# A change to a kernel

A Trainium2 kernel in raw Bass. Each change is traced through the code before it is run; then its result is given, and at the end why.

## The inputs

From the reference program:

~~~python
kernel_name = 'mk_conv_preact_d2_conv_nchw256_r4_df77d2'
~~~

The reference program's inputs, by name, type and shape:

~~~text
x: float32 [8, 64, 16, 16]
L0_conv_in_proj_w: float32 [324, 64]
L0_conv_conv_w: float32 [128, 4]
L0_conv_conv_b: float32 [128]
L0_conv_dt_bias: float32 [4]
L0_conv_A_log: float32 [4]
L0_conv_D: float32 [4]
L0_conv_norm_w: float32 [64]
L0_conv_out_proj_w: float32 [64, 128]
L0_conv_se_w1: float32 [16, 64]
L0_conv_se_b1: float32 [16]
L0_conv_se_w2: float32 [64, 16]
L0_conv_se_b2: float32 [64]
L1_conv_bn1_g: float32 [64]
L1_conv_bn1_b: float32 [64]
L1_conv_bn1_m: float32 [64]
L1_conv_bn1_v: float32 [64]
L1_conv_conv1_w: float32 [64, 64, 3, 3]
L1_conv_bn2_g: float32 [64]
L1_conv_bn2_b: float32 [64]
L1_conv_bn2_m: float32 [64]
L1_conv_bn2_v: float32 [64]
L1_conv_conv2_w: float32 [64, 64, 3, 3]
L1_conv_threshold: float32 [1]
~~~

## The kernel

This version passes the check below. Parts that the changes do not touch are left out, as marked.

~~~python
from contextlib import ExitStack
import numpy as np
import concourse.bass as bass
from concourse import mybir
ALU = mybir.AluOpType
ACT = mybir.ActivationFunctionType
AX = mybir.AxisListType
F32 = mybir.dt.float32
BF16 = mybir.dt.bfloat16
P = 128
BATCH, CH, SIDE = 8, 64, 16
TOK = SIDE * SIDE
HALF_B = BATCH // 2
COLS = HALF_B * TOK
BANK = 512
HEADS, HDIM, NST, TAPS = 4, 16, 32, 4
CHUNK = 64
TILES = BATCH * TOK // P
IH = TILES * HEADS
PSIDE = SIDE + 2
W33 = 9 * CH
PARTS = 3
GRP = 16
GROUPS = IH // GRP
SELK = 2 * PARTS * GRP
# ... lines 26 to 40 left out
K_ID, K_HALF, K_ROW, K_DELTA, K_SEL = 0, 128, 320, 384, 448
K_N = 480
L_1, L_2, L_3, L_N = 0, 64, 96, 128
A_XS, A_B, A_C, A_Z, A_DT = 0, 64, 96, 128, 192
A_TAP = 128
A_N = 208
B_Z0, B_X0, B_O1, B_O2, B_F1, B_F2 = 0, 64, 128, 192, 256, 288
B_N = 416
UP = TAPS - 1 + TOK
def build(nc, x, wa, cw, wb, vec, cst, c1n, c1t, c2t, out):
    with ExitStack() as ctx:
        def sb(name, shape, dt=F32):
            return ctx.enter_context(nc.sbuf_tensor(name, shape, dt))
        def sem(name):
            return ctx.enter_context(nc.semaphore(name))
        x_sb = sb("x_sb", [P, HALF_B, TOK])
        wa_sb = sb("wa_sb", [P, A_N])
        wb_sb = sb("wb_sb", [P, B_N])
# ... lines 59 to 63 left out
        ident = cs[:, K_ID:K_ID + P]
        pair = vc[:, V_PAIR:V_PAIR + P]
        half_ones = cs[:, K_HALF:K_HALF + P]
        one_row = cs[0:1, K_HALF:K_HALF + CH]
# ... lines 68 to 78 left out
        xc = sb("xc", [P, HALF_B, TOK])
        bc = sb("bc", [P, 2, TOK])
        csilu = sb("csilu", [P, 2, TOK])
        dtx = sb("dtx", [P, IH])
        dta = sb("dta", [P, IH])
        dtb = sb("dtb", [P, IH])
        dtz = sb("dtz", [P, IH])
        dtp = sb("dtp", [P, IH])
        dt = sb("dt", [P, IH])
        aexp = sb("aexp", [P, HEADS])
        dam = sb("dam", [P, P])
        rem = sb("rem", [P, IH])
        damp = sb("damp", [P, GROUPS, 2, PARTS, GRP], BF16)
        rsel = sb("rsel", [P, CHUNK], BF16)
        sel = sb("sel", [SELK, GRP, P], BF16)
        rows3 = sb("rows3", [SELK, GROUPS, CHUNK], BF16)
        onesq = sb("onesq", [P, P])
        upto = sb("upto", [P, P])
# ... lines 97 to 110 stand in the diff
        zbf = sb("zbf", [P, BANK], BF16)
        sz = sb("sz", [P, COLS])
        sg0 = sb("sg0", [P, COLS])
        g0 = sb("g0", [P, COLS])
        lxb = sb("lxb", [P, COLS])
        dtw = sb("dtw", [P, IH, HDIM])
        yd = sb("yd", [P, COLS])
        ydx = sb("ydx", [P, COLS])
        y1 = sb("y1", [P, COLS])
        yg = sb("yg", [P, COLS])
        ysq = sb("ysq", [P, COLS])
        r0 = sb("r0", [P, TILES])
        rt = sb("rt", [P, TILES])
# ... lines 124 to 155 left out
        aw = sb("aw", [P, 2])
        mxs = sb("mxs", [1, CH])
        mxr = sb("mxr", [1, 1])
        sc = sb("sc", [P, 64])
# ... lines 160 to 168 stand in the diff
        ld_w1n, ld_w1t, ld_w2t = (sem(n) for n in ("ld_w1n", "ld_w1t", "ld_w2t"))
        st_out = sem("st_out")
        dve_step, pool_step = sem("dve_step"), sem("pool_step")
        zero_bf, zero_dam, zero_xdz, zero_conv, zero_eps, masks_ready = (
            sem(n) for n in ("zero_bf", "zero_dam", "zero_xdz", "zero_conv", "zero_eps", "masks_ready"))
        sel_ready, delta_ready = sem("sel_ready"), sem("delta_ready")
        mv_ready, msq_ready, gm_ready, var_ready, rstd_ready, nbias_ready, u_dve, u_act = (
            sem(n) for n in ("mv_ready", "msq_ready", "gm_ready", "var_ready", "rstd_ready", "nbias_ready", "u_dve", "u_act"))
        ones_ready, cw_ready, tap_ready, zero_u = (sem(n) for n in ("ones_ready", "cw_ready", "tap_ready", "zero_u"))
        xs_proj, b_proj, c_proj, dt_proj, z_proj, z0_proj, x0_proj = (
            sem(n) for n in ("xs_proj", "b_proj", "c_proj", "dt_proj", "z_proj", "z0_proj", "x0_proj"))
# ... lines 180 to 190 stand in the diff
            sem(n) for n in ("xt_ready", "bt_ready", "bt_sb", "xd_ready", "x2_ready"))
        s_ready, h_ready, yi_ready, ya_ready = (sem(n) for n in ("s_ready", "h_ready", "yi_ready", "ya_ready"))
        yg_ready, ysq_ready, ssq_ready, r0_ready, rr_ready, rr_wide, yn_ready, o_ready = (
            sem(n) for n in ("yg_ready", "ysq_ready", "ssq_ready", "r0_ready", "rr_ready", "rr_wide", "yn_ready", "o_ready"))
        osum_ready, osq_ready, oxs_ready, mom_ready = (
            sem(n) for n in ("osum_ready", "osq_ready", "oxs_ready", "mom_ready"))
        s4_ready, f1_ready, f1_sb, f2_ready, sg_ready, x1_ready = (
            sem(n) for n in ("s4_ready", "f1_ready", "f1_sb", "f2_ready", "sg_ready", "x1_ready"))
        onep_ready, res_ready, relu1, h1_ready, conv1, relu2, h2_ready, conv2, o_done = (
            sem(n) for n in ("onep_ready", "res_ready", "relu1", "h1_ready", "conv1", "relu2", "h2_ready", "conv2", "o_done"))
        a4_ready, aw_ready, mxr_ready, norm_ready, hard_ready, w_mm, w_copy, w_pool, w_act = (sem(n) for n in ("a4_ready", "aw_ready", "mxr_ready", "norm_ready", "hard_ready", "w_mm", "w_copy", "w_pool", "w_act"))
        std_ready, w_norm, w_int, wq_ready, bn_ready, norm_w_ready, abs_sum, act_sum, w_stats, bn1_ready = (
            sem(n) for n in ("std_ready", "w_norm", "w_int", "wq_ready", "bn_ready", "norm_w_ready", "abs_sum", "act_sum", "w_stats", "bn1_ready"))
        block = ctx.enter_context(nc.Block())
# ... lines 205 to 210 stand in the diff
        def _(sp):
            sp.dma_start(x_sb[:, 0:2, :], x[:, 0:2, :]).then_inc(ld_x0, 16)
            sp.dma_start(vc[:, :], vec).then_inc(ld_vec, 16)
            sp.dma_start(wa_sb[:, :], wa).then_inc(ld_wa, 16)
# ... lines 215 to 223 left out
        def _(pe):
            mul = nc.tensor.matmul
            def pair_stats(bank, col, turn):
# ... lines 227 to 230 left out
                mul(o[:, :, 1], pair, msq[:, :], start=False, stop=True).then_inc(gm_ready, 1)
            def keep_warm(count, bank=WARM):
                for _ in range(count):
                    mul(ps[:, bank, :], zbf[:, 0:P], zbf[:, :], start=True, stop=True)
# ... lines 235 to 240 left out
            mul(ps[:, CWB, :], onesq[0:1, :], cw_sb[:, :], start=True, stop=True).then_inc(cw_ready, 1)
            keep_warm(6)
            pe.wait_ge(ld_wa, 16)
            for j in range(2):
                for b in range(2):
# ... lines 246 to 249 left out
                    for k in range(2):
                        col = HEADS * tile(j, b, k)
                        at = TAPS - 1 + P * k
                        last = mul(ps[:, DTB, col:col + 8], u[:, 2 * j + b, at:at + P], wa_sb[:, A_DT + 8 * j:A_DT + 8 * j + 8],
# ... lines 254 to 261 stand in the diff
                for k in range(TAPS):
                    for h, j, p in halves:
                        for b in range(2):
                            q = 32 * (2 * p + b)
                            last = mul(ps[q:q + 32, BC[j], bank_col:bank_col + TOK], wtap[half(h), k, at:at + 32],
                                       u[half(h), 2 * j + b, k:k + TOK], start=(k == 0), stop=(k == TAPS - 1),
                                       tile_position=(CH * h, q))
                return last
            def x_projection(k):
                for h, j, p in halves:
                    last = mul(ps[half(p), XS[j], :], wtap[half(h), k, A_XS:A_XS + CH], u[half(h), 2 * j:2 * j + 2, k:k + TOK],
                               start=(k == 0), stop=(k == TAPS - 1), tile_position=(CH * h, CH * p))
# ... lines 274 to 280 left out
            mul(ps[:, STAT, 0:1], pair, aw[:, 0:1], start=True, stop=True).then_inc(w_mm, 1)
# ... lines 282 to 292 left out
            mul(pairs[:, 1], half_ones[:, 0:1].broadcast_to([P, P]), by_k[:, :, 1, :], start=False, stop=True).then_inc(sums_ready, 1)
            pe.wait_ge(dt_wide, 1)
            for j in range(2):
                for t in range(4):
                    at = HEADS * (8 * j + 2 * t)
                    last = mul(ps[:, LXB[j], P * t:P * t + P], dtw[:, at:at + 8, :].rearrange("p i d -> p (i d)"), upto[:, :],
                               start=True, stop=True)
                last.then_inc(prefix_sums, 1)
            pe.wait_ge(lx_ready, 1)
            pe.wait_ge(parts_ready, 2)
            pe.wait_ge(sel_ready, 2)
            for g in range(GROUPS):
# ... lines 305 to 334 stand in the diff
                    last = mul(ps[half(p), bank[j], :], at[half(h), :], u[half(h), 2 * j:2 * j + 2, TAPS - 1:UP], start=True, stop=True,
                               tile_position=(CH * h, CH * p))
                last.then_inc(done, 1)
            pe.wait_ge(lxb_ready, 2)
            pe.wait_ge(rows_sb, 1)
            spread_rows(0)
            spread_rows(1)
            x_projection(1)
            spread_rows(2)
            x_projection(2)
            spread_rows(3)
# ... lines 346 to 353 stand in the diff
            gate(ZB, wb_sb[:, B_Z0:B_Z0 + CH], z0_proj)
# ... lines 355 to 388 stand in the diff
                    o = ps[32 * q:32 * q + 32, HB, :].rearrange("p (c j e) -> p c j e", j=2, e=CH)[:, :, j, :]
                    for c in (0, 2):
                        k = c // 2
# ... lines 392 to 413 stand in the diff
                    for b in range(2):
                        q = 2 * p + b
                        s = slice(32 * q, 32 * q + 32)
                        for c in range(1, 4):
                            col = CHUNK * (4 * j + c)
                            last = mul(ps[half(p), YI[b], col:col + CHUNK], hc[s, c - 1, j, :],
                                       csilu[s, j, CHUNK * c:CHUNK * c + CHUNK], start=True, stop=True, tile_position=(32 * q, 64 * p))
                last.then_inc(yi_ready, 1)
            def gated_share(j):
                for b in range(2):
                    for p in range(2):
                        h = p ^ j
                        at = BANK * j + TOK * b
                        mul(ps[half(h), PO[2 * j + b], 0:TOK], wb_sb[half(p), B_O1:B_O1 + CH], g0[half(p), at:at + TOK],
                            start=True, stop=False, tile_position=(CH * p, CH * h))
            def squares(j):
# ... lines 430 to 432 left out
                for t in range(4):
                    at = slice(BANK * j + P * t, BANK * j + P * t + P)
                    last = mul(ps[:, SSQ[j], 2 * t:2 * t + 2], ysq[:, at], cs[:, K_HALF + CH * j:K_HALF + CH * j + P:CH], start=False, stop=(t == 3))
                last.then_inc(ssq_ready, 1)
            def widen(j, b):
                for k in range(2):
                    for p in range(2):
                        i = tile(j, b, k, p ^ j)
                        last = mul(ps[half(p), RB[j][b], P * k:P * k + P], rr[:, i:i + 1].broadcast_to([P, CH]), ident, start=True, stop=True)
                last.then_inc(rr_wide, 1)
            def project(j, b):
                pe.wait_ge(yn_ready, 2 * j + b + 1)
                for p in range(2):
                    h = p ^ j
                    at = BANK * j + TOK * b
                    last = mul(ps[half(h), PO[2 * j + b], 0:TOK], wo2[half(p), :], yn[half(p), at:at + TOK],
                               start=False, stop=True, tile_position=(CH * p, CH * h))
                last.then_inc(o_ready, 1)
            def out_sums(j):
                for p in range(2):
                    h = p ^ j
                    mul(ps[half(h), OSUM[j], 16:18], wb_sb[half(p), B_O1:B_O1 + CH], g0s[half(p), 2 * j:2 * j + 2],
                        start=True, stop=False, tile_position=(CH * p, CH * h))
# ... lines 456 to 478 stand in the diff
            widen(0, 1)
            pe.wait_ge(norm_w_ready, 1)
            project(0, 0)
# ... lines 482 to 492 left out
            mul(ps[0:32, SE[1], 0:4], wb_sb[:, B_F1:B_F1 + 32], s4[:, :], start=True, stop=True).then_inc(f1_ready, 1)
# ... lines 494 to 497 left out
            mul(ps[:, SE[1], 4:8], wb_sb[0:32, B_F2:B_F2 + P], f1[:, :], start=True, stop=True).then_inc(f2_ready, 1)
            keep_warm(4, CONV[0])
            pe.wait_ge(mom_ready, 4)
            mul(sums2, pair, mom[:, :, :], start=False, stop=True).then_inc(gm_ready, 1)
            keep_warm(16, CONV[0])
            def conv(turn, wk, src):
                for tap in range(9):
                    dy, dx = divmod(tap, 3)
                    for far in range(2):
                        b = turn + 2 * far
                        for row in (0, CH):
                            col = CH - row if far else row
                            last = mul(ps[col:col + CH, CONV[turn] + far, 0:TOK], wk[row:row + CH, tap, :],
                                       src[row:row + CH, b, dy:dy + SIDE, dx:dx + SIDE], start=(tap == 0), stop=(tap == 8),
                                       tile_position=(row, col))
# ... lines 513 to 522 left out
        def _(act):
            go = nc.scalar.activation
# ... lines 525 to 548 left out
            go(dtb[:, :], dta[:, :], ACT.Exp).then_inc(dt_exp, 1)
            act.wait_ge(w_stats, 1)
            act.wait_ge(ld_w2t, 16)
            go(wjunk[:, :], w2t[:, :], ACT.Copy, accum_out=wsum[:, 1:2]).then_inc(act_sum, 1)
# ... lines 553 to 555 left out
            for c2 in range(2):
                s = slice(64 * c2, 64 * c2 + 64)
                go(dam[s, IH * c2:IH * c2 + IH], dtp[s, :], ACT.Exp, scale=-1.0).then_inc(da_ready, 1)
            act.wait_ge(w_mm, 1)
            go(sc[:, 0:1], ps[:, STAT, 0:1], ACT.Copy, scale=1.0 / W33)
            go(mxs[:, :], ps[0:1, STAT, 8:8 + CH], ACT.Copy).then_inc(w_copy, 1)
            act.wait_ge(sums_ready, 1)
            go(lx[:, :], ps[:, DTB, CHUNK:CHUNK + L_N], ACT.Exp, scale=-1.0).then_inc(lx_ready, 1)
            for j in range(2):
                act.wait_ge(prefix_sums, j + 1)
                go(lxb[:, BANK * j:BANK * j + BANK], ps[:, LXB[j], :], ACT.Exp, scale=-1.0).then_inc(lxb_ready, 1)
            act.wait_ge(b_proj, 1)
# ... lines 568 to 598 stand in the diff
            def first_root(j):
                act.wait_ge(ssq_ready, j + 1)
                go(r0[:, 8 * j:8 * j + 8], ps[:, SSQ[j], 0:8], ACT.Abs_reciprocal_sqrt, scale=1.0 / CH).then_inc(r0_ready, 1)
            def out_square(b):
# ... lines 603 to 605 left out
                go(junk_a[:, :], ps[:, PO[b], 0:TOK], ACT.Square,
                   accum_out=osq[:, b:b + 1]).then_inc(osq_ready, 1)
                act.wait_ge(osq_ready, b + 1)
            def scaled_weights(c, w, ld):
                act.wait_ge(ld, 16)
                go(w[:, :], w[:, :], ACT.Relu, scale=sc[:, 40 + c:41 + c], bias=sc[:, 44 + c:45 + c]).then_inc(w_norm, 1)
# ... lines 612 to 619 left out
            act.wait_ge(w_pool, 1)
            go(sc[:, 26:27], sc[:, 24:25], ACT.Sigmoid, scale=-1.0).then_inc(w_act, 1)
# ... lines 622 to 646 left out
        def _(dve):
            n = [0]
            def seal(ins):
                n[0] += 1
                ins.then_inc(dve_step, 1)
                dve.wait_ge(dve_step, n[0])
            vec_ = nc.vector
            ts, tt, stt = vec_.tensor_scalar, vec_.tensor_tensor, vec_.scalar_tensor_tensor
            def channel_stats(turn):
                for b in range(HALF_B):
                    last = vec_.bn_aggr(mv[:, b, :], st[:, b, :])
# ... lines 658 to 671 left out
            for m, ld in enumerate((ld_x0, ld_x1)):
                dve.wait_ge(ld, 16)
                for b in (2 * m, 2 * m + 1):
                    last = vec_.bn_stats(st[:, b, :], x_sb[:, b, :])
# ... lines 676 to 711 left out
            def parts(step):
                for c2 in range(2):
# ... lines 714 to 720 left out
                    elif step == 2:
                        ins = vec_.tensor_copy(damp[s, :, c2, 1, :], r3)
                    else:
                        ins = tt(damp[s, :, c2, 2, :], r3, damp[s, :, c2, 1, :], ALU.subtract).then_inc(parts_ready, 1)
# ... lines 725 to 730 left out
            dve.wait_ge(w_copy, 1)
            vec_.tensor_reduce(mxr[:, :], mxs[:, :], AX.X, ALU.max).then_inc(mxr_ready, 1)
            dve.wait_ge(row_ready, 1)
# ... lines 734 to 740 stand in the diff
                products(g)
# ... lines 742 to 783 stand in the diff
            def gated_y(j):
# ... lines 785 to 795 stand in the diff
                seal(ts(w[:, :], w[:, :], LEVELS, MAGIC, ALU.min, ALU.add))
                ts(wk[:, :, :].rearrange("p a c -> p (a c)"), w[:, :], MAGIC, LEVELS / 2, ALU.subtract, ALU.subtract).then_inc(wq_ready, 1)
            def gate_product(b):
# ... lines 799 to 805 stand in the diff
                dve.wait_ge(r0_ready, j + 1)
                seal(stt(rt[:, at], ps[:, SSQ[j], 0:8], -0.5 / CH, r0[:, at], ALU.mult, ALU.mult))
                seal(tt(rt[:, at], rt[:, at], r0[:, at], ALU.mult))
                stt(rr[:, at], rt[:, at], 1.5, r0[:, at], ALU.add, ALU.mult).then_inc(rr_ready, 1)
            def normalize(j, b):
                at = slice(BANK * j + TOK * b, BANK * j + TOK * b + TOK)
                dve.wait_ge(rr_wide, 2 * j + b + 1)
                stt(yn[:, at], ps[:, RB[j][b], 0:TOK], 1.0, yg[:, at], ALU.mult, ALU.mult,
                    accum_out=ysum[:, 2 * j + b:2 * j + b + 1]).then_inc(yn_ready, 1)
            def out_times_x(turn, b):
                dve.wait_ge(o_ready, b + 1)
                if b % 2 == 0:
                    dve.wait_ge(osq_ready, b + 1)
# ... lines 819 to 837 stand in the diff
            integer_weights(0, w1t, wk1)
            root(1)
            normalize(0, 0)
# ... lines 841 to 846 left out
            vec_.tensor_copy(s4[:, :].rearrange("p (j b) -> p j b", j=2), ps[:, OSUM[0]:OSUM[1] + 1:OSUM[1] - OSUM[0], 16:18]).then_inc(s4_ready, 1)
            out_times_x(2, 3)
            out_times_x(3, 2)
            def residual(b):
                stt(x1[:, b, :], ps[:, PO[b], 0:TOK], sg[:, b:b + 1], x_sb[:, b, :],
                    ALU.mult, ALU.add).then_inc(x1_ready, 1)
            dve.wait_ge(s4_ready, 1)
            dve.wait_ge(sg_ready, 1)
            stt(mom[:, :, 0], s4[:, :], 1.0 / TOK, sg[:, :], ALU.mult, ALU.mult).then_inc(mom_ready, 1)
            dve.wait_ge(osq_ready, 4)
            stt(mt[:, :], osq[:, :], 0.5, sg[:, :], ALU.mult, ALU.mult).then_inc(mom_ready, 1)
            dve.wait_ge(mom_ready, 2)
            tt(mt[:, :], mt[:, :], oxs[:, :], ALU.add).then_inc(mom_ready, 1)
# ... lines 860 to 890 left out
            for turn, bs in enumerate(ROUNDS):
# ... lines 892 to 895 left out
                ts(h2[:, bs, 1:1 + SIDE, 1:1 + SIDE], qb[:, bs, :].rearrange("p b (y x) -> p b y x", x=SIDE), MAGIC, MAGIC,
                   ALU.add, ALU.subtract).then_inc(h2_ready, 1)
            dve.wait_ge(res_ready, 2)
            dve.wait_ge(conv2, 1)
            stt(o_sb[:, ROUNDS[0], :], ps[:, CONV[0]:CONV[0] + 2, 0:TOK], 2.0 / (LEVELS * LEVELS), res[:, ROUNDS[0], :],
                ALU.mult, ALU.add).then_inc(o_done, 1)
            dve.wait_ge(res_ready, 4)
            dve.wait_ge(conv2, 2)
            for far in range(2):
                stt(o_sb[:, 1 + 2 * far, :], ps[:, CONV[1] + far, 0:TOK], 2.0 / (LEVELS * LEVELS), res[:, 1 + 2 * far, :],
                    ALU.mult, ALU.add).then_inc(o_done, 1)
        @block.gpsimd
        def _(pool):
            n = [0]
            def seal(ins):
                n[0] += 1
                ins.then_inc(pool_step, 1)
                pool.wait_ge(pool_step, n[0])
            gp = nc.gpsimd
            gp.memset(onesq[:, :], 1.0).then_inc(ones_ready, 1)
            pool.wait_ge(ones_ready, 1)
            seal(gp.memset(mhalf[:, :], -0.5))
# ... lines 918 to 924 stand in the diff
            gp.memset(epsc[:, :], CH * EPS).then_inc(zero_eps, 1)
            pool.wait_ge(zero_eps, 1)
            gp.memset(h1[:, :, :, :], 0.0)
# ... lines 928 to 933 left out
            gp.affine_select(upto[:, :], half_ones, [[1, P]], ALU.is_ge, 0.0, base=0, channel_multiplier=-1)
            gp.affine_select(after[:, :], half_ones, [[-1, P]], ALU.is_gt, 0.0, base=0, channel_multiplier=1)
            gp.affine_select(after2[:, :], onesq[:, :], [[-1, P]], ALU.is_gt, 0.0, base=0, channel_multiplier=1).then_inc(masks_ready, 1)
            pool.wait_ge(masks_ready, 1)
            gp.tensor_scalar(rsel[:, :], cs[:, K_ROW:K_ROW + CHUNK], 1.0, 0.0, ALU.mult, ALU.add).then_inc(sel_ready, 1)
            pool.wait_ge(sel_ready, 1)
            gp.tensor_scalar(sel[:, :, :].rearrange("p e (c s) -> p (e c) s", c=2), wide(cs[0:SELK, K_SEL:K_SEL + 2 * GRP], CHUNK),
                             1.0, 0.0, ALU.mult, ALU.add).then_inc(sel_ready, 1)
            pool.wait_ge(sel_ready, 2)
            gp.tensor_scalar(delta[:, :].rearrange("p (e t) -> p e t", t=CHUNK),
                             cs[:, K_DELTA:K_DELTA + CHUNK].unsqueeze(1).broadcast_to([P, 8, CHUNK]),
                             1.0, 0.0, ALU.mult, ALU.add).then_inc(delta_ready, 1)
            pool.wait_ge(delta_ready, 1)
# ... lines 947 to 952 stand in the diff
            pool.wait_ge(norm_w_ready, 1)
            seal(gp.memset(sc[:, 32:34], 0.5))
            seal(gp.memset(sc[:, 34:36], -1.0))
            seal(gp.tensor_scalar(bnp[:, 4:5], vc[:, V_V1:V_V1 + 1], EPS, None, ALU.add))
            seal(gp.tensor_scalar(bnp[:, 5:6], vc[:, V_V2:V_V2 + 1], EPS, None, ALU.add))
# ... lines 958 to 961 left out
            seal(gp.tensor_tensor(bnp[:, 7:8], bnp[:, 5:6], vc[:, V_M2:V_M2 + 1], ALU.mult))
            seal(gp.tensor_tensor(bnp[:, 6:7], vc[:, V_B1:V_B1 + 1], bnp[:, 6:7], ALU.subtract))
            seal(gp.tensor_tensor(bnp[:, 7:8], vc[:, V_B2:V_B2 + 1], bnp[:, 7:8], ALU.subtract))
# ... lines 965 to 970 stand in the diff
            seal(gp.tensor_tensor(sc[:, 2:3], sc[:, 0:1], sc[:, 1:2], ALU.mult))
            gp.tensor_tensor(sc[:, 24:25], vc[:, V_TH:V_TH + 1], sc[:, 2:3], ALU.subtract).then_inc(norm_ready, 1)
            pool.wait_ge(hard_ready, 1)
            gp.tensor_scalar(sc[:, 9:11], wmv[:, :, 0], sc[:, 8:9], None, ALU.mult).then_inc(w_pool, 1)
            pool.wait_ge(w_pool, 1)
            pool.wait_ge(w_copy, 3)
            seal(gp.tensor_tensor(sc[:, 15:16], sc[:, 12:13], sc[:, 34:35], ALU.pow))
            seal(gp.tensor_scalar(sc[:, 4:6], sc[:, 13:15], sc[:, 15:16], None, ALU.mult))
            seal(gp.tensor_tensor(sc[:, 6:8], wmv[:, :, 0], sc[:, 4:6], ALU.subtract))
            seal(gp.tensor_tensor(sc[:, 6:8], sc[:, 6:8], sc[:, 6:8], ALU.mult))
            seal(gp.tensor_tensor(sc[:, 6:8], sc[:, 6:8], wmv[:, :, 1], ALU.add))
            seal(gp.tensor_scalar(sc[:, 6:8], sc[:, 6:8], float(W33), None, ALU.mult))
            gp.tensor_scalar(sc[:, 16:18], sc[:, 6:8], sc[:, 8:9], None, ALU.mult).then_inc(w_pool, 1)
            pool.wait_ge(w_pool, 2)
# ... lines 985 to 987 left out
            pool.wait_ge(w_copy, 4)
# ... lines 989 to 994 left out
            gp.tensor_scalar(sc[:, 44:46], sc[:, 44:46], 1.0, LEVELS / 2, ALU.add, ALU.mult).then_inc(std_ready, 1)
# ... lines 996 to 1001 left out
            seal(gp.tensor_tensor(bnp[:, 3:4], bnp[:, 7:8], sc[:, 27:28], ALU.mult))
# ... lines 1003 to 1006 left out
def constants():
# ... lines 1008 to 1010 left out
    c[:, K_HALF:K_HALF + P] = r[:, None] // 64 == r[None] // 64
    c[:, K_HALF + P:K_HALF + P + CH] = r[:, None] < 64
    t = np.arange(CHUNK)
# ... lines 1014 to 1020 stand in the diff
    o = np.zeros((2, k, 2, n), w.dtype)
    o[0, :, 0] = w
    o[1, :, 1] = w
    return o.reshape(2 * k, 2 * n)
def kernel(x, L0_conv_in_proj_w, L0_conv_conv_w, L0_conv_conv_b, L0_conv_dt_bias, L0_conv_A_log, L0_conv_D, L0_conv_norm_w,
# ... lines 1026 to 1035 left out
    for h in range(2):
# ... lines 1037 to 1041 left out
        for j in range(2):
            at = A_DT + 8 * j + 4 * (h ^ j)
# ... lines 1044 to 1052 left out
    for col, s, rep in ((V_CBX, slice(0, 64), 2), (V_CBB, slice(64, 96), 4), (V_CBC, slice(96, 128), 4)):
        vec[:, col] = np.tile(cb[s], rep)
    vec[:, V_D] = np.tile(np.repeat(np.asarray(L0_conv_D), HDIM), 2)
    for col, a in ((V_NW, L0_conv_norm_w), (V_G1, L1_conv_bn1_g), (V_B1, L1_conv_bn1_b), (V_M1, L1_conv_bn1_m),
                   (V_V1, L1_conv_bn1_v), (V_G2, L1_conv_bn2_g), (V_B2, L1_conv_bn2_b), (V_M2, L1_conv_bn2_m),
                   (V_V2, L1_conv_bn2_v), (V_SB2, L0_conv_se_b2)):
        vec[:, col] = np.tile(np.asarray(a), 2)
# ... lines 1060 to 1080 left out
~~~

## The check

Each version is built for the chip and then run in the instruction-level simulator with its race detector on. The run must end, and the outputs must be finite and agree with the reference within bounds. A version can fail by a data race, a semaphore race, a deadlock, NaN or inf, wrong values, a read of memory that it has not written, or a refusal by the build. The simulator fills memory that was never written with NaN and refuses most reads of bytes that still belong to an earlier tile. The race detector takes semaphore waits and drains, with what follows from them, as order. Queue order serves between TensorE's matmuls and transposes, except in the row-tile case below; on another engine it does not order a compute instruction's write after an earlier compute instruction's read, whatever the distance. It also counts as data races, when nothing orders them, two engines on one PSUM bank and 32-partition quadrant, reads included; two matmuls from different row tiles of one tiling mode into one bank and quadrant; and two Pool instructions in which different Q7 cores both read or both write the same 16 partitions, the cores being counted from each operand's start partition. A wait on an engine's compute instruction covers its earlier compute instructions. Most reads of SBUF or PSUM bytes last written under another tensor's name are refused, padding included.

## Change 1, to the kernel above

~~~diff
--- before.py
+++ after.py
@@ -97,14 +97,15 @@
         after = sb("after", [P, P])
         after2 = sb("after2", [P, P])
         lx = sb("lx", [P, L_N])
-        dl1 = sb("dl1", [P, IH])
-        dl23 = sb("dl23", [P, 2, 4, 8])
+        dtc = sb("dtc", [P, HALF_B, TOK])
+        xd = sb("xd", [P, HALF_B, TOK])
+        dtv = sb("dtv", [P, IH, HDIM])
+        bc2 = sb("bc2", [P, 2, 4, 2, CHUNK])
         delta = sb("delta", [P, BANK])
-        ell = sb("ell", [P, 2, 4, 2, HEADS, CHUNK])
-        gsb = sb("gsb", [P, TILES, CHUNK])
-        mm = sb("mm", [P, TILES, HEADS, CHUNK])
+        ell = sb("ell", [P, 2, 8, 2, 2, CHUNK])
+        mm = sb("mm", [P, 4, 8, 2, CHUNK])
         bt = sb("bt", [P, 4, 4, NST])
-        xdz = sb("xdz", [P, TILES, HEADS, 2, HDIM])
+        xdz = sb("xdz", [P, TILES, 2, 2, 2, HDIM])
         x2a = sb("x2a", [CH, TILES, HEADS, HDIM])
         x2b = sb("x2b", [P, 2, 4, 2, CH])
         hc = sb("hc", [P, 3, 2, CH])
@@ -160,9 +161,10 @@
         bnp = sb("bnp", [P, 8])
         ps = ctx.enter_context(nc.psum_tensor("ps", [P, 8, BANK], F32))
         XS, BC, DTB, STAT, WARM, CWB = (0, 1), (2, 3), 4, 7, 6, 0
-        LXB, SPREAD, GB, ZB, XTB, BTB = (5, 6), (5, 6), (2, 3), (2, 3), (0, 1), 4
-        HB, YI, YA, SSQ, RB, PO = 4, (5, 6), ((0, 1), (2, 3)), (0, 2), ((1, 3), (0, 2)), (4, 7, 5, 6)
-        SE, OSUM, CONV = (0, 1), (1, 3), (2, 5)
+        LXB, SPREAD, ZB, XTB, BTB, DTC = (5, 6), (5, 6), (2, 3), (0, 1), 4, 7
+        GB, X0B, NORM, HB, YI, YA = ((4, 7), (2, 3)), (5, 6), 3, 0, (1, 4), (7, 2)
+        SSQ, RB, PO = (1, 4), ((7, 1), (2, 4)), (3, 0, 5, 6)
+        SE, OSUM, CONV = (7, 1), (2, 4), (2, 5)
         ROUNDS = (slice(0, 4, 2), slice(1, 4, 2))
         ld_x0, ld_x1, ld_wa, ld_cw, ld_vec, ld_cst, ld_wb = (
             sem(n) for n in ("ld_x0", "ld_x1", "ld_wa", "ld_cw", "ld_vec", "ld_cst", "ld_wb"))
@@ -180,11 +182,11 @@
         x_silu, b_silu, c_silu = (sem(n) for n in ("x_silu", "b_silu", "c_silu"))
         a_ready, dt_arg, dt_neg, dt_exp, dt_ready, da_ready, parts_ready = (
             sem(n) for n in ("a_ready", "dt_arg", "dt_neg", "dt_exp", "dt_ready", "da_ready", "parts_ready"))
-        row_ready, rows_sb, sums_ready, lx_ready, dl_ready = (
-            sem(n) for n in ("row_ready", "rows_sb", "sums_ready", "lx_ready", "dl_ready"))
+        row_ready, rows_sb, sums_ready, lx_ready, dtv_ready, bc2_ready, dtc_ready, dtc_sb, xdt_ready = (
+            sem(n) for n in ("row_ready", "rows_sb", "sums_ready", "lx_ready", "dtv_ready", "bc2_ready", "dtc_ready", "dtc_sb", "xdt_ready"))
         spread, scanned = sem("spread"), sem("scanned")
         silu_z, z0_silu, gated0 = sem("silu_z"), sem("z0_silu"), sem("gated0")
-        g_half, g_ready, g_sb, m_ready = (sem(n) for n in ("g_half", "g_ready", "g_sb", "m_ready"))
+        g_half, g_ready, m_ready = (sem(n) for n in ("g_half", "g_ready", "m_ready"))
         dt_wide, prefix_sums, lxb_ready, yd_zero, yd_ready, ydx_ready = (
             sem(n) for n in ("dt_wide", "prefix_sums", "lxb_ready", "yd_zero", "yd_ready", "ydx_ready"))
         xt_ready, bt_ready, bt_sb, xd_ready, x2_ready = (
@@ -205,6 +207,8 @@
         tiles = [(j, b, k) for j in range(2) for b in range(2) for k in range(2)]
         def tile(j, b, k, h=0):
             return 8 * j + 4 * b + 2 * k + h
+        def half(p):
+            return slice(CH * p, CH * p + CH)
         def wide(ap, n):
             return ap.unsqueeze(2).broadcast_to([ap.shape[0], ap.shape[1], n])
         @block.sync
@@ -254,8 +258,6 @@
                                    start=True, stop=True)
             last.then_inc(dt_proj, 1)
             halves = [(h, j, h ^ j) for h in range(2) for j in range(2)]
-            def half(p):
-                return slice(CH * p, CH * p + CH)
             pe.wait_ge(zero_u, 1)
             pe.wait_ge(tap_ready, 1)
             def state_projection(at, bank_col):
@@ -305,30 +307,38 @@
                 last = mul(ps[0:SELK, DTB, 256 + CHUNK * g:256 + CHUNK * g + CHUNK],
                            damp[:, g, :, :, :].rearrange("p c a e -> p (c a e)"), rsel[:, :], start=True, stop=True)
             last.then_inc(row_ready, 1)
+            def channel_steps(j):
+                for t in range(4):
+                    at = HEADS * (8 * j + 2 * t)
+                    last = mul(ps[:, DTC, P * t:P * t + P], dtv[:, at:at + 8, :].rearrange("p i d -> p (i d)"), ident, start=True, stop=True)
+                last.then_inc(dtc_ready, 1)
+            pe.wait_ge(w_copy, 1)
+            pe.wait_ge(dtv_ready, 1)
+            channel_steps(0)
             def spread_rows(g):
                 if g >= 2:
                     pe.wait_ge(scanned, g - 1)
                 j, i4 = divmod(g, 4)
-                o = ps[:, SPREAD[g % 2], :].rearrange("p (b h t) -> p b h t", b=2, t=CHUNK)
-                for head in range(HEADS):
-                    last = mul(o[:, :, head, :], sel[:, HEADS * i4 + head, :], rows3[:, 2 * j:2 * j + 2, :], start=True, stop=True)
+                o = ps[:, SPREAD[g % 2], :].rearrange("p (m b t) -> p m b t", b=2, t=CHUNK)
+                for m in range(4):
+                    last = mul(o[:, m, :, :], sel[:, 4 * i4 + m, :], rows3[:, 2 * j:2 * j + 2, :], start=True, stop=True)
                 last.then_inc(spread, 1)
-            def inner_products(p, b):
-                s = slice(64 * p + 32 * b, 64 * p + 32 * b + 32)
-                for j in range(2):
-                    for c in range(4):
-                        k, c2 = divmod(c, 2)
-                        t = slice(CHUNK * c, CHUNK * c + CHUNK)
-                        col = CHUNK * (4 * j + 2 * k + p)
-                        last = mul(ps[half(c2), GB[b], col:col + CHUNK], bc[s, j, t], csilu[s, j, t],
-                                   start=True, stop=True, tile_position=(s.start, CH * c2))
+            def inner_products(j, p):
+                for k in range(2):
+                    for c2 in range(2):
+                        for b in range(2):
+                            s = slice(64 * p + 32 * b, 64 * p + 32 * b + 32)
+                            c = 2 * k + c2
+                            col = CHUNK * (4 * k + 2 * p + c2)
+                            last = mul(ps[:, GB[j][b], col:col + CHUNK], bc2[s, j, c, :, :].rearrange("n e t -> n (e t)"),
+                                       csilu[s, j, CHUNK * c:CHUNK * c + CHUNK], start=True, stop=True, tile_position=(s.start, 0))
                 last.then_inc(g_half if p == 0 else g_ready, 1)
             def x_to_tokens(j):
-                pe.wait_ge(x_silu, j + 1)
+                pe.wait_ge(xdt_ready, j + 1)
                 for b in range(2):
                     for k in range(2):
                         col = P * (2 * b + k)
-                        last = nc.tensor.transpose(ps[:, XTB[j], col:col + P], xc[:, 2 * j + b, P * k:P * k + P], ident)
+                        last = nc.tensor.transpose(ps[:, XTB[j], col:col + P], xd[:, 2 * j + b, P * k:P * k + P], ident)
                 last.then_inc(xt_ready, 1)
             def gate(bank, at, done):
                 for h, j, p in halves:
@@ -346,8 +356,10 @@
             x_projection(3).then_inc(xs_proj, 1)
             spread_rows(4)
             pe.wait_ge(mxr_ready, 1)
-            mul(ps[0:CH, STAT, 80:81], one_row, mxr[:, :], start=True, stop=True)
-            mul(ps[CH:P, STAT, 80:81], one_row, mxr[:, :], start=True, stop=True).then_inc(w_mm, 1)
+            mul(ps[0:CH, DTB, 80:81], one_row, mxr[:, :], start=True, stop=True)
+            mul(ps[CH:P, DTB, 80:81], one_row, mxr[:, :], start=True, stop=True).then_inc(w_mm, 1)
+            pe.wait_ge(dtc_sb, 1)
+            channel_steps(1)
             pe.wait_ge(b_silu, 1)
             pe.wait_ge(c_silu, 1)
             pe.wait_ge(ld_wb, 16)
@@ -355,34 +367,36 @@
             spread_rows(5)
             pe.wait_ge(x_silu, 2)
             x_to_tokens(0)
-            x_to_tokens(1)
             spread_rows(6)
+            pe.wait_ge(w_copy, 2)
             for j in range(2):
                 for k in range(2):
                     last = nc.tensor.transpose(ps[:, BTB, P * (2 * j + k):P * (2 * j + k) + P], bc[:, j, P * k:P * k + P], ident)
             last.then_inc(bt_ready, 1)
+            x_to_tokens(1)
             spread_rows(7)
             pe.wait_ge(z0_silu, 2)
-            for b in range(2):
-                inner_products(0, b)
-            for b in range(2):
-                pe.wait_ge(g_half, b + 1)
-                inner_products(1, b)
+            gate(ZB, wa_sb[:, A_Z:A_Z + CH], z_proj)
+            pe.wait_ge(bt_sb, 1)
+            pe.wait_ge(dtc_sb, 2)
+            pe.wait_ge(bc2_ready, 1)
+            inner_products(0, 0)
+            pe.wait_ge(g_half, 1)
+            inner_products(0, 1)
+            pe.wait_ge(silu_z, 2)
             pe.wait_ge(w_pool, 1)
             pe.wait_ge(w_stats, 2)
-            mul(ps[:, STAT, 96:99], half_ones, sc[:, 8:11], start=True, stop=True).then_inc(w_mm, 1)
-            pe.wait_ge(g_sb, 2)
-            gate(ZB, wb_sb[:, B_X0:B_X0 + CH], x0_proj)
-            pe.wait_ge(scanned, 8)
-            gate(SPREAD, wa_sb[:, A_Z:A_Z + CH], z_proj)
-            pe.wait_ge(bt_sb, 1)
+            mul(ps[:, NORM, 96:99], half_ones, sc[:, 8:11], start=True, stop=True).then_inc(w_mm, 1)
+            pe.wait_ge(w_copy, 3)
+            inner_products(1, 0)
+            pe.wait_ge(g_half, 2)
+            inner_products(1, 1)
             pe.wait_ge(x2_ready, 6)
             for j in range(2):
                 for q in range(4):
                     p, b = divmod(q, 2)
                     o = ps[32 * q:32 * q + 32, HB, :].rearrange("p (c j e) -> p c j e", j=2, e=CH)[:, :, j, :]
-                    for c in (1, 2):
-                        mul(o[:, c], bt[:, 2 * j, q, :], x2b[:, c - 1, 2 * j + b, p, :], start=(j == 0 and c == 1), stop=False)
+                    mul(o[:, 1:3], bt[:, 2 * j, q, :], x2b[:, :, 2 * j + b, p, :], start=(j == 0), stop=False)
             for j in range(2):
                 for q in range(4):
                     p, b = divmod(q, 2)
@@ -392,22 +406,20 @@
                         last = mul(o[:, c], bt[0:CH, 2 * j + k, q, :], x2a[:, tile(j, b, k, p), :, :], start=False,
                                    stop=(j == 1 and c == 2), tile_position=(0, 32 * q))
             last.then_inc(s_ready, 1)
+            pe.wait_ge(scanned, 8)
+            gate(X0B, wb_sb[:, B_X0:B_X0 + CH], x0_proj)
             def inside(j, b):
-                for c2 in range(2):
-                    s = half(c2)
-                    for k in range(2):
-                        for e in range(2):
-                            for p in range(2):
-                                for pr in range(2):
-                                    q0 = 64 * p + 32 * pr
-                                    i, head = tile(j, b, k, p), 2 * pr + e
-                                    col = CHUNK * (2 * b + k)
-                                    last = mul(ps[q0:q0 + 32, YA[j][c2], col:col + CHUNK], xdz[s, i, head, :, :], mm[s, i, head, :],
-                                               start=(b, k, e) == (0, 0, 0), stop=(b, k, e) == (1, 1, 1), tile_position=(64 * c2, q0))
+                for k in range(2):
+                    for c2 in range(2):
+                        for p in range(2):
+                            for r in range(2):
+                                q0 = 64 * p + 32 * r
+                                col = TOK * b + P * k + CHUNK * c2
+                                last = mul(ps[q0:q0 + 32, YA[j], col:col + CHUNK], xdz[:, tile(j, b, k, p), c2, r, :, :],
+                                           mm[:, 2 * j + b, 4 * k + 2 * p + c2, r, :], start=True, stop=True, tile_position=(0, q0))
                 return last
-            pe.wait_ge(w_pool, 2)
-            mul(ps[:, STAT, 112:114], half_ones, sc[:, 16:18], start=True, stop=True).then_inc(w_mm, 1)
             pe.wait_ge(h_ready, 1)
+            pe.wait_ge(m_ready, 1)
             pe.wait_ge(silu_z, 2)
             for j in range(2):
                 for p in range(2):
@@ -456,23 +468,22 @@
                     last = mul(ps[half(h), OSUM[j], 16:18], wo2[half(p), :], ysum[half(p), 2 * j:2 * j + 2],
                                start=False, stop=True, tile_position=(CH * p, CH * h))
                 last.then_inc(osum_ready, 1)
-            pe.wait_ge(xd_ready, 4)
-            pe.wait_ge(m_ready, 1)
+            pe.wait_ge(m_ready, 2)
             inside(0, 0)
-            pe.wait_ge(m_ready, 2)
             inside(0, 1).then_inc(ya_ready, 1)
+            pe.wait_ge(w_pool, 2)
+            mul(ps[:, HB, 448:450], half_ones, sc[:, 16:18], start=True, stop=True).then_inc(w_mm, 1)
+            pe.wait_ge(m_ready, 4)
+            inside(1, 0)
+            inside(1, 1).then_inc(ya_ready, 1)
             pe.wait_ge(gated0, 4)
             pe.wait_ge(w_copy, 4)
+            keep_warm(4, PO[0])
             gated_share(0)
-            pe.wait_ge(m_ready, 3)
-            inside(1, 0)
-            pe.wait_ge(m_ready, 4)
-            inside(1, 1).then_inc(ya_ready, 1)
             pe.wait_ge(zero_eps, 1)
+            pe.wait_ge(yd_ready, 2)
             squares(0)
-            pe.wait_ge(ydx_ready, 2)
             gated_share(1)
-            keep_warm(2, YA[0][1])
             squares(1)
             pe.wait_ge(rr_ready, 1)
             widen(0, 0)
@@ -568,31 +579,39 @@
             go(bc[:, :, :], ps[:, BC[0]:BC[0] + 2, 0:TOK], ACT.Silu, bias=vc[:, V_CBB:V_CBB + 1]).then_inc(b_silu, 1)
             act.wait_ge(c_proj, 1)
             go(csilu[:, :, :], ps[:, BC[0]:BC[0] + 2, TOK:2 * TOK], ACT.Silu, bias=vc[:, V_CBC:V_CBC + 1]).then_inc(c_silu, 1)
+            def channel_steps(j):
+                act.wait_ge(dtc_ready, j + 1)
+                go(dtc[:, 2 * j:2 * j + 2, :], ps[:, DTC, :].rearrange("p (b t) -> p b t", b=2), ACT.Copy).then_inc(dtc_sb, 1)
+            channel_steps(0)
             act.wait_ge(xs_proj, 1)
             for j in range(2):
                 go(xc[:, 2 * j:2 * j + 2, :], ps[:, XS[j], :].rearrange("p (b t) -> p b t", b=2), ACT.Silu,
                    bias=vc[:, V_CBX:V_CBX + 1]).then_inc(x_silu, 1)
             act.wait_ge(w_mm, 2)
-            go(sc[:, 1:2], ps[:, STAT, 80:81], ACT.Copy).then_inc(w_copy, 1)
+            go(sc[:, 1:2], ps[:, DTB, 80:81], ACT.Copy).then_inc(w_copy, 1)
+            channel_steps(1)
             act.wait_ge(z0_proj, 1)
             for j in range(2):
                 go(sg0[:, BANK * j:BANK * j + BANK], ps[:, ZB[j], :], ACT.Silu).then_inc(z0_silu, 1)
             act.wait_ge(bt_ready, 1)
             go(bt[:, :, :, :].rearrange("p c q n -> p (c q n)"), ps[:, BTB, :], ACT.Copy).then_inc(bt_sb, 1)
-            g_by_b = gsb[:, :, :].rearrange("p (j b i) t -> p b j (i t)", j=2, b=2)
-            for b in range(2):
-                act.wait_ge(g_ready, b + 1)
-                go(g_by_b[:, b], ps[:, GB[b], :].rearrange("p (j c) -> p j c", j=2), ACT.Copy).then_inc(g_sb, 1)
+            act.wait_ge(z_proj, 1)
+            for j in range(2):
+                go(sz[:, BANK * j:BANK * j + BANK], ps[:, ZB[j], :], ACT.Silu).then_inc(silu_z, 1)
+            act.wait_ge(zero_xdz, 1)
+            for j in range(2):
+                act.wait_ge(xt_ready, j + 1)
+                for c2 in range(2):
+                    for e in range(2):
+                        heads = ps[half(c2), XTB[j], :].rearrange("s (i r e d) -> s i r e d", r=2, e=2, d=HDIM)
+                        go(xdz[half(e), 8 * j:8 * j + 8, c2, :, e, :], heads[:, :, :, e, :], ACT.Copy).then_inc(xd_ready, 1)
             act.wait_ge(w_mm, 3)
-            go(sc[:, 12:15], ps[:, STAT, 96:99], ACT.Copy).then_inc(w_copy, 1)
-            act.wait_ge(z_proj, 1)
-            for j in range(2):
-                go(sz[:, BANK * j:BANK * j + BANK], ps[:, SPREAD[j], :], ACT.Silu).then_inc(silu_z, 1)
+            go(sc[:, 12:15], ps[:, NORM, 96:99], ACT.Copy).then_inc(w_copy, 1)
             act.wait_ge(s_ready, 1)
             go(hc[:, :, :, :].rearrange("p c j e -> p (c j e)"), ps[:, HB, 0:6 * CH], ACT.Copy).then_inc(h_ready, 1)
             go(preload[:, :], vc[:, V_V1:V_V1 + 1], ACT.Abs_reciprocal_sqrt)
             act.wait_ge(w_mm, 4)
-            go(sc[:, 18:20], ps[:, STAT, 112:114], ACT.Copy).then_inc(w_copy, 1)
+            go(sc[:, 18:20], ps[:, HB, 448:450], ACT.Copy).then_inc(w_copy, 1)
             def squared(j):
                 act.wait_ge(yg_ready, j + 1)
                 go(ysq[:, BANK * j:BANK * j + BANK], yg[:, BANK * j:BANK * j + BANK], ACT.Square).then_inc(ysq_ready, 1)
@@ -734,7 +753,8 @@
             vec_.tensor_copy(rows3[:, :, :], ps[0:SELK, DTB, 256:512].rearrange("p (g t) -> p g t", t=CHUNK)).then_inc(rows_sb, 1)
             def products(g):
                 dve.wait_ge(spread, g + 1)
-                dst = ell[:, g // 4, g % 4, :, :, :].rearrange("p b h t -> p (b h t)")
+                i4 = g % 4
+                dst = ell[:, g // 4, 2 * i4:2 * i4 + 2, :, :, :].rearrange("p c r b t -> p (c r b t)")
                 vec_.tensor_tensor_scan(dst, ps[:, SPREAD[g % 2], :], delta[:, :], 0.0, ALU.mult, ALU.add).then_inc(scanned, 1)
             dve.wait_ge(delta_ready, 1)
             for g in range(7):
@@ -742,42 +762,28 @@
             dve.wait_ge(norm_ready, 1)
             tt(sc[:, 8:9], sc[:, 2:3], vc[:, V_TH:V_TH + 1], ALU.is_gt).then_inc(hard_ready, 1)
             products(7)
-            dve.wait_ge(lx_ready, 1)
-            tt(dl1[0:CH, :], dt[0:CH, :], lx[0:CH, L_1:L_1 + IH], ALU.mult)
-            dt_k0 = dt[:, :].rearrange("p (m k e) -> p m k e", k=2, e=8)[:, :, 0, :]
-            tt(dl23[:, :, :, :], dt_k0.unsqueeze(1).broadcast_to([P, 2, 4, 8]),
-               lx[:, L_2:L_N].rearrange("p (z m e) -> p z m e", z=2, e=8), ALU.mult).then_inc(dl_ready, 1)
-            dt_v = dt[:, :].rearrange("p (i r e) -> p i r e", r=2, e=2)
-            xdz_v = xdz[:, :, :, :, :].rearrange("p i (r e) a d -> p i r e a d", e=2)
-            def dt_x(j):
+            def x_to_end(j):
                 dve.wait_ge(xt_ready, j + 1)
-                src = ps[:, XTB[j], :].rearrange("p (i r e d) -> p i r e d", r=2, e=2, d=HDIM)
-                for e in range(2):
-                    i8 = slice(8 * j, 8 * j + 8)
-                    tt(xdz_v[:, i8, :, e, e, :], src[:, :, :, e, :],
-                       dt_v[:, i8, :, e].unsqueeze(3).broadcast_to([P, 8, 2, HDIM]), ALU.mult).then_inc(xd_ready, 1)
-            def x_to_end(j):
+                ends = lx[:, L_2:L_N].rearrange("p (z m e) -> p z m e", z=2, e=8)
                 x_t = ps[:, XTB[j], :].rearrange("p (b k e d) -> p b k e d", b=2, k=2, d=HDIM)
                 tt(x2a[:, 8 * j:8 * j + 8, :, :].rearrange("p i e d -> p (i e) d"),
                    ps[0:CH, XTB[j], :].rearrange("p (e d) -> p e d", d=HDIM),
-                   wide(dl1[0:CH, 32 * j:32 * j + 32], HDIM), ALU.mult).then_inc(x2_ready, 1)
+                   wide(lx[0:CH, L_1 + 32 * j:L_1 + 32 * j + 32], HDIM), ALU.mult).then_inc(x2_ready, 1)
                 for z in range(2):
                     tt(x2b[:, z, 2 * j:2 * j + 2, :, :].rearrange("p b h (e d) -> p b (h e) d", d=HDIM), x_t[:, :, 0],
-                       dl23[:, z, 2 * j:2 * j + 2, :].unsqueeze(3).broadcast_to([P, 2, 8, HDIM]), ALU.mult).then_inc(x2_ready, 1)
-            dve.wait_ge(zero_xdz, 1)
-            dve.wait_ge(dl_ready, 1)
-            for j in range(2):
-                dt_x(j)
+                       ends[:, z, 2 * j:2 * j + 2, :].unsqueeze(3).broadcast_to([P, 2, 8, HDIM]), ALU.mult).then_inc(x2_ready, 1)
+            dve.wait_ge(lx_ready, 1)
+            for j in range(2):
                 x_to_end(j)
             def blocks(j, b):
-                i4 = slice(8 * j + 4 * b, 8 * j + 4 * b + 4)
-                g = gsb[:, i4, :].unsqueeze(2).broadcast_to([P, 4, HEADS, CHUNK])
-                tt(mm[:, i4, :, :], ell[:, j, :, b, :, :], g, ALU.mult).then_inc(m_ready, 1)
+                dve.wait_ge(g_ready, j + 1)
+                g = ps[:, GB[j][b], :].rearrange("p (m t) -> p m t", t=CHUNK).unsqueeze(2).broadcast_to([P, 8, 2, CHUNK])
+                tt(mm[:, 2 * j + b, :, :, :], ell[:, j, :, :, b, :], g, ALU.mult).then_inc(m_ready, 1)
             def decayed(j):
                 at = slice(BANK * j, BANK * j + BANK)
                 later = lambda ap: ap.rearrange("p (b t) -> p b t", b=2)[:, :, CHUNK:TOK]
                 dve.wait_ge(yi_ready, 2)
-                tt(later(yd[:, at]), ps[:, YI[0]:YI[0] + 2, TOK * j + CHUNK:TOK * j + TOK], later(lxb[:, at]), ALU.mult).then_inc(yd_ready, 1)
+                tt(later(yd[:, at]), ps[:, YI[0]:YI[1] + 1:YI[1] - YI[0], TOK * j + CHUNK:TOK * j + TOK], later(lxb[:, at]), ALU.mult).then_inc(yd_ready, 1)
                 dve.wait_ge(yd_ready, j + 1)
                 stt(ydx[:, at], xc[:, 2 * j:2 * j + 2, :].rearrange("p b t -> p (b t)"), vc[:, V_D:V_D + 1], yd[:, at],
                     ALU.mult, ALU.add).then_inc(ydx_ready, 1)
@@ -785,11 +791,7 @@
                 at = slice(BANK * j, BANK * j + BANK)
                 dve.wait_ge(ya_ready, j + 1)
                 dve.wait_ge(ydx_ready, j + 1)
-                by_chunk = "p (m c t) -> p m c t"
-                a0 = YA[j][0]
-                seal(tt(y1[:, at].rearrange(by_chunk, c=2, t=CHUNK),
-                        ps[:, a0:a0 + 2, 0:4 * CHUNK].rearrange("p c (m t) -> p m c t", t=CHUNK),
-                        ydx[:, at].rearrange(by_chunk, c=2, t=CHUNK), ALU.add))
+                seal(tt(y1[:, at], ps[:, YA[j], :], ydx[:, at], ALU.add))
                 tt(yg[:, at], y1[:, at], sz[:, at], ALU.mult).then_inc(yg_ready, 1)
             def integer_weights(c, w, wk):
                 dve.wait_ge(w_norm, c + 1)
@@ -799,7 +801,7 @@
                 at = slice(TOK * b, TOK * b + TOK)
                 dve.wait_ge(x0_proj, 1)
                 dve.wait_ge(z0_silu, 2)
-                stt(g0[:, at], ps[:, ZB[b // 2], TOK * (b % 2):TOK * (b % 2) + TOK], 1.0, sg0[:, at], ALU.mult, ALU.mult,
+                stt(g0[:, at], ps[:, X0B[b // 2], TOK * (b % 2):TOK * (b % 2) + TOK], 1.0, sg0[:, at], ALU.mult, ALU.mult,
                     accum_out=g0s[:, b:b + 1]).then_inc(gated0, 1)
             def root(j):
                 at = slice(8 * j, 8 * j + 8)
@@ -819,19 +821,17 @@
                 stt(junk_v[:, :], ps[:, PO[b], 0:TOK], 1.0, x_sb[:, b, :], ALU.mult, ALU.mult,
                     accum_out=oxs[:, b:b + 1]).then_inc(oxs_ready, 1)
                 dve.wait_ge(oxs_ready, turn + 1)
-            dve.wait_ge(g_sb, 2)
             blocks(0, 0)
             blocks(0, 1)
             blocks(1, 0)
+            blocks(1, 1)
             for b in range(HALF_B):
                 gate_product(b)
             dve.wait_ge(yd_zero, 1)
             dve.wait_ge(lxb_ready, 2)
-            dve.wait_ge(scanned, 8)
             decayed(0)
             dve.wait_ge(silu_z, 2)
             gated_y(0)
-            blocks(1, 1)
             decayed(1)
             gated_y(1)
             root(0)
@@ -918,7 +918,7 @@
             seal(gp.memset(dam[:, :], 0.0))
             gp.memset(damp[:, :, :, :, :], 0.0).then_inc(zero_dam, 1)
             pool.wait_ge(zero_dam, 1)
-            gp.memset(xdz[:, :, :, :, :], 0.0).then_inc(zero_xdz, 1)
+            gp.memset(xdz[:, :, :, :, :, :], 0.0).then_inc(zero_xdz, 1)
             pool.wait_ge(zero_xdz, 1)
             gp.memset(yd[:, :].rearrange("p (b t) -> p b t", t=TOK)[:, :, 0:CHUNK], 0.0).then_inc(yd_zero, 1)
             pool.wait_ge(yd_zero, 1)
@@ -947,6 +947,8 @@
             pool.wait_ge(dt_ready, 1)
             gp.tensor_scalar(dtw[:, :, :], wide(dtp[:, :], HDIM), 1.0, 0.0, ALU.mult, ALU.add).then_inc(dt_wide, 1)
             pool.wait_ge(dt_wide, 1)
+            gp.tensor_scalar(dtv[:, :, :], wide(dt[:, :], HDIM), 1.0, 0.0, ALU.mult, ALU.add).then_inc(dtv_ready, 1)
+            pool.wait_ge(dtv_ready, 1)
             pool.wait_ge(ld_vec, 16)
             pool.wait_ge(ld_wb, 16)
             gp.tensor_scalar(wo2[:, :], wb_sb[:, B_O2:B_O2 + CH], vc[:, V_NW:V_NW + 1], None, ALU.mult).then_inc(norm_w_ready, 1)
@@ -965,6 +967,15 @@
             seal(gp.tensor_scalar(bnp[:, 0:1], bnp[:, 4:5], LEVELS, None, ALU.mult))
             gp.tensor_scalar(bnp[:, 1:2], bnp[:, 6:7], LEVELS, None, ALU.mult).then_inc(bn1_ready, 1)
             pool.wait_ge(bn1_ready, 1)
+            pool.wait_ge(b_silu, 1)
+            gp.tensor_scalar(bc2[:, :, :, :, :].rearrange("n j c e t -> n (j c) e t"),
+                             bc[:, :, :].rearrange("n j (c t) -> n (j c) t", t=CHUNK).unsqueeze(2).broadcast_to([P, 8, 2, CHUNK]),
+                             1.0, 0.0, ALU.mult, ALU.add).then_inc(bc2_ready, 1)
+            for j in range(2):
+                bs = slice(2 * j, 2 * j + 2)
+                pool.wait_ge(x_silu, j + 1)
+                pool.wait_ge(dtc_sb, j + 1)
+                gp.tensor_tensor(xd[:, bs, :], xc[:, bs, :], dtc[:, bs, :], ALU.mult).then_inc(xdt_ready, 1)
             pool.wait_ge(w_copy, 2)
             pool.wait_ge(w_stats, 2)
             seal(gp.tensor_tensor(sc[:, 1:2], sc[:, 1:2], sc[:, 34:35], ALU.pow))
@@ -1014,7 +1025,8 @@
     c[:, K_ROW:K_ROW + CHUNK] = (r[:, None] % 64 == t) & (t > 0)
     c[:, K_DELTA:K_DELTA + CHUNK] = r[:, None] % 64 == t
     k, m = np.arange(SELK), np.arange(2 * GRP)
-    c[0:SELK, K_SEL:K_SEL + 2 * GRP] = (k[:, None] % GRP == m // 2) & (k[:, None] // (PARTS * GRP) == m % 2)
+    head = m // 8 * 4 + m // 2 % 2 * 2 + m % 2
+    c[0:SELK, K_SEL:K_SEL + 2 * GRP] = (k[:, None] % GRP == head) & (k[:, None] // (PARTS * GRP) == m // 4 % 2)
     return c
 def twice(w):
     k, n = w.shape
~~~

### Trace

1. The diff, hunk by hunk.
- Buffers: `dl1`, `dl23` and `gsb` go. `dtc`, `xd`, `dtv` and `bc2` come (4 KiB a partition each). `ell`, `mm` and `xdz` are reshaped.
- PSUM map: DTC=7, GB=((4,7),(2,3)), X0B=(5,6), NORM=3, HB=0, YI=(1,4), YA=(7,2), SSQ=(1,4), with new RB, PO, SE and OSUM.
- Semaphores: `dl_ready` and `g_sb` go; `dtv_ready`, `bc2_ready`, `dtc_ready`, `dtc_sb` and `xdt_ready` come. `half` moves outward.
- PE: `channel_steps`, reordered `spread_rows`, `inner_products(j, p)` with 128 output columns, transposes of `xd`, the z and x0 gates in other banks, `inside` with K=128.
- ACT: copies to `dtc`; copies from XTB into `xdz`; the `gsb` copies go.
- DVE: `dt_x` goes, `x_to_end` uses `lx` directly, `blocks` reads PSUM, `gated_y` reads one bank.
- Pool: `dtv`, `bc2` and `xd`. Host: a new selector.

2. Sizes. `ell` was 2·4·2·4·64 = 4096 floats and is 2·8·2·2·64 = 4096. `mm` stays 4096 and `xdz` stays 2048. Growth is 16 KiB less 4.5 KiB, about 11.5 KiB. Declarations are left out, so the total cannot be formed.

3. Does the selector match the layout? `sel[:, 4*i4+m, e]` has index 8·i4+2m+e. `head = m // 8 * 4 + m // 2 % 2 * 2 + m % 2` gives 4·i4+2r+e with r = m%2, and `m // 4 % 2` gives c2 = m//2. PSUM order (m b t) therefore equals (c2 r b t), the order of `dst`. For i4=0, m=3, e=1: head 3, c2 1. For i4=3, m=0, e=0: head 12, c2 0. `blocks` indexes `ell` by 2·i4+c2 = 4k+2p+c2, the column formula of `inner_products`. The values agree.

4. `inside`: partition half e of `xdz` holds head 2r+e in slot a=e, with zeros elsewhere. K=128 against `mm` yields 32 rows (a d) at q0=64p+32r. That is the right block diagonal. `act.wait_ge(zero_xdz, 1)` orders the memset before the copies.

5. Bank 7: `pe.wait_ge(w_copy, 1)` follows the ACT reads of STAT and precedes `channel_steps(0)`; `dtc_sb` 1 precedes `channel_steps(1)`; `dtc_sb` 2 precedes `inner_products(0, 0)`. Bank 4, column 80: the `lx` read ended by `lx_ready`, and the rows read by `rows_sb`. The transposes to BTB follow `w_copy` 2. These are ordered.

6. Row tiles: `inner_products(0, 0)` uses row 0 into bank 4 and row 32 into bank 7; p=1 uses rows 64 and 96 into the same two banks. `pe.wait_ge(g_half, 1)` stands between. For j=1, `g_half` 2 does the same in banks 2 and 3, and NORM in bank 3 is closed by `w_copy` 3.

7. Could the waits form a cycle? `xdt_ready` 2 needs `dtc_sb` 2, which needs `w_mm` 2 and PE's second `channel_steps`, both issued before `x_to_tokens(1)`. DVE reaches `scanned` 7 without `norm_ready`; PE's `spread_rows(7)` needs only 6. ACT's third `w_mm` needs `w_pool` 1, hence `hard_ready`, hence `norm_ready`, which needs `w_copy` 2. No cycle shows in the printed lines.

8. Now XTB, banks 0 and 1. Before, only DVE read them (`dt_x` and `x_to_end`). Now ACT does `act.wait_ge(xt_ready, j + 1)` and reads `ps[half(c2), XTB[j], :]` four times per j, incrementing `xd_ready`. DVE does `dve.wait_ge(xt_ready, j + 1)` and reads `ps[0:CH, XTB[j], :]` once and `x_t[:, :, 0]` twice over all partitions. Both read bank 0 for j=0 and bank 1 for j=1, on all four quadrants. Does anything order them?

9. What ACT has waited for at its j=0 copies: `z0_proj`, `bt_ready`, `z_proj`, `zero_xdz`, `xt_ready` 1. `z_proj` comes from PE after `spread_rows(7)`, which waited for `scanned` 6. So ACT knows DVE only up to products(5), well before `x_to_end(0)`. None of these waits mentions `x2_ready`.

10. What DVE has waited for at `x_to_end(0)`: `spread` 8, `norm_ready` 1, `lx_ready`, `xt_ready` 1. `norm_ready` comes from Pool after `w_copy` 2 and `dtc_sb` 2, so DVE knows ACT through `channel_steps(1)`. The `xdz` copies come later on ACT. The old `dve.wait_ge(dl_ready, 1)` would not have named ACT either.

11. Does a later wait order j=1? DVE goes from `x_to_end(0)` to `x_to_end(1)` with only `xt_ready` 2. ACT goes from j=0 to j=1 with the same. `xd_ready` has no waiter in the printed lines: PE's `xd_ready, 4` was removed, and DVE has none. The PE joins both only afterwards, through `w_copy` 3 and `x2_ready` 6, before it writes HB in bank 0. That protects the write, not the two readers from each other.

12. The rule of the Trainium skill's PSUM page: any two of TensorE, ScalarE and VectorE on one bank and quadrant raise a collision, ScalarE read with VectorE read included. The check counts such reads too. Contrast `out_times_x`, which waits `osq_ready` so that DVE's read of PO follows ACT's.

13. Remaining places. `blocks` reads bank 4 or 7 after `g_ready` 1 and 2 or 3 after `g_ready` 2, while PE writes other banks. YI in bank 4 follows `m_ready` 1; YI in bank 1 follows `x2_ready` 6 and `w_copy` 3. YA 7 follows `m_ready` 2 and YA 2 follows `m_ready` 4. SSQ 1 and 4 follow `yd_ready` 2. X0B follows `scanned` 8. The strided slice `YI[0]:YI[1]+1:3` names banks 1 and 4. The new ACT patterns have three free dimensions with starts at 0 or 64. The patterns raise no refusal.

14. Weighing: the arithmetic and the PE writes close. One fault stands on every schedule as a missing order: ACT's `xdz` copies and DVE's `x_to_end(j)` read the same PSUM bank and quadrants, released by the same `xt_ready`, with no semaphore between them. The forecast is a data race by PSUM bank conflict on banks 0 and 1.

Verdict before the run: it fails with a data race (chance of passing: 6 in 100).

### Result

The version failed with a data race.

~~~text
PsumBankConflict: PSUM bank conflict (core 0): Activation READ(ps) and the earlier DVE READ(ps) both use PSUM bank 0, partitions 0-31, and nothing orders them: the earlier instruction is DVE instruction #57 and engine Activation is only synchronized with DVE instructions through #51.
Prior Instruction I-955 : DVE TensorTensor out=[dt.float32@x2b_set+512:[[1024, 128], [1, 256]]] in=[dt.float32@ps_set:[[4096, 128], [256, 2], [1, 128]], dt.float32@lx_set+96:[[128, 128], [1, 16], [0, 16]]] op=AluOpType.mult  update:S[x2_ready]++1
Current Instruction I-784 : ACT Activation wait:S[xt_ready]>=1 out=[dt.float32@xdz_set:[[2048, 64], [128, 8], [32, 2], [1, 16]]] in=[dt.float32@ps_set:[[4096, 64], [32, 16], [1, 16]], 0, 1, 0] func=ActivationFunctionType.Copy  update:S[xd_ready]++1
~~~

## Trying a fix

Steps 8 to 11 found it: I-955, DVE #57, is `x_to_end(0)`'s last bank 0 read; I-784 is an ACT `xdz` copy, knowing DVE only through #51, `products(5)`. ACT must wait for three `x2_ready` counts per j, which also orders `products(7)` before `blocks(1, 0)`.

~~~diff
--- before.py
+++ after.py
@@ -602,4 +602,5 @@
             for j in range(2):
                 act.wait_ge(xt_ready, j + 1)
+                act.wait_ge(x2_ready, 3 * j + 3)
                 for c2 in range(2):
                     for e in range(2):
~~~

Counts 3 and 6 end DVE's reads of banks 0 and 1 before ACT's copies. No cycle shows: `x_to_end` needs only earlier ACT work. Through `w_copy` 3 and `g_ready` 2 the wait also reaches `blocks(1, 0)`, whose self-wait on `dl_ready` the change removed. Left-out waits around the remapped OSUM and RB, both now banks 2 and 4, remain the main risk; a pass is still likely. Chance of passing: 86 in 100.

The patched version passed the check.

The run confirms the added wait: the patched version passed, and was not run on a chip. It cures the fault. ACT's copies for one j now wait for `x_to_end(j)` and for the DVE work before it, `products(6)` and `products(7)` included, which the first version let them overlap; ACT's j = 0 copies may still overlap `x_to_end(1)`. The `xt_ready` wait is now redundant. The forecast's "both now banks 2 and 4" holds for OSUM and `RB[1]`; `RB[0]` is (7, 1). The left-out waits around these banks cannot be checked in the printed lines; only the pass speaks for them.

## Why change 1 failed

The deciding rule comes from the message, and the Trainium skill's PSUM page agrees: ScalarE and VectorE reads of one bank and quadrant collide, and colliding readers mostly get wrong data. Before the change only DVE read XTB, through `dt_x` and `x_to_end`, so no such pair existed. On a chip the two reported reads, I-955 and I-784, would collide if they overlapped in time; this was not run.

The trace in hindsight. The forecast was right, and steps 8 to 11 decided it.

Two steps are loose. Step 1 gives `inner_products` "128 output columns"; each matmul writes 128 output partitions and 64 columns. Step 12 says `out_times_x` "waits `osq_ready` so that DVE's read of PO follows ACT's"; the code waits only under `if b % 2 == 0`, so for `b` 1 and 3 the printed lines show no such wait.

The trace also passed over `blocks(1, 0)`: with `dve.wait_ge(dl_ready, 1)` gone, no printed wait ordered its read of `ell` after `products(7)`, and step 14's "One fault" leaves this out. The patched version's wait supplies that order too, through `w_copy` 3 and `g_ready` 2. The first run reported only bank 0; the pass of the patched version covers bank 1 and the other banks of step 13 in the simulator, and bears out step 7's absence of a cycle.

To carry over. When a change gives a second engine a read of a PSUM bank, list every engine that accesses that bank and check that waits, direct or through other engines, order each pair on one quadrant, because a ScalarE read and a VectorE read of one bank and quadrant already collide.
